# A change to a kernel

A Trainium2 kernel in raw Bass. Each change is traced through the code before it is run; then its result is given, and at the end why.

## The inputs

From the reference program:

~~~python
kernel_name = 'mk_flamingo_gated_d2_seqx_r8_ba0e2f'
~~~

The reference program's inputs, by name, type and shape:

~~~text
x: float32 [8, 56, 128]
ctx_1024: float32 [8, 1500, 128]
g_xattn: float32 [2]
g_ffn: float32 [2]
L0_ffn_w_q: float32 [128, 1024]
L0_ffn_keys: float32 [8, 32, 2, 64]
L0_ffn_w_down: float32 [8192, 128]
L0_ffn_w_up: float32 [8192, 128]
L1_xattn_Wq: float32 [128, 128]
L1_xattn_bq: float32 [128]
L1_xattn_Wk: float32 [128, 128]
L1_xattn_bk: float32 [128]
L1_xattn_Wv: float32 [128, 128]
L1_xattn_bv: float32 [128]
L1_xattn_Wo: float32 [128, 128]
L1_xattn_bo: float32 [128]
L1_ffn_W_router: float32 [128, 8]
L1_ffn_b_router: float32 [8]
L1_ffn_W1: float32 [8, 128, 512]
L1_ffn_b1: float32 [8, 512]
L1_ffn_W2: float32 [8, 512, 128]
L1_ffn_b2: float32 [8, 128]
~~~

## The kernel

This version passes the check below. Parts that the changes do not touch are left out, as marked.

~~~python
from contextlib import ExitStack
import concourse.bass as bass
from concourse import mybir
ALU = mybir.AluOpType
ACT = mybir.ActivationFunctionType
AX_X = mybir.AxisListType.X
F32 = mybir.dt.float32
BF16 = mybir.dt.bfloat16
F16 = mybir.dt.float16
I32 = mybir.dt.int32
U32 = mybir.dt.uint32
P = 128
BIG = 1.0e20
EPS = 1.0e-5
def view(ap, dims, offset=0):
    return bass.AP(tensor=ap.tensor, offset=ap.offset + offset, ap=[list(ap.ap[0])] + dims)
def build_gated_layers(nc, x_T, ctx_T, ctx_nat, g_xattn, g_ffn, weights, fold_w, w_tab, W1, W2, out):
    NB, NJ, D = out.shape
    NI = ctx_T.shape[1] // NB
    TOK = NB * NJ
    LB = P // NB
    C = 100
    NS = NI // C
    assert NS * C == NI and NS < LB and D == P
    BS = LB * (NJ + NS - 2)
    assert NI <= 2048
    STEPS = NJ + NS - 1
    PADJ = NS - 1
    JW = NJ + PADJ
    SLOT = C + 1
    OFF = float(NS * SLOT + 1)
    NEVER = 4096.0
    assert 2 * LB * SLOT - OFF <= 2048
    PIECE = 500
    NPIECE = NI // PIECE
    SPP = PIECE // C
    PAIRS = NB // 2
    UN = NPIECE * PAIRS
    J64 = P // 2
    SQ_RING, D_RING = 3, 3
    TB = 5
    NTB = STEPS // TB
    assert NTB * TB == STEPS
    KRING = 4
    STORES = 8
    FIRST_VALUE_HOP = 6
    DT_STEPS = PIECE // C
    NHK, NK = 8, 32
    FOLD = fold_w.shape[1] // 3 * 2
    NH = 16
    DH = D // NH
    HQ = NH * NJ
    NCH = -(-NI // P)
    VT, VTW = NH // 2, 2 * DH + 1
    VW = VT * VTW
    UNITS = NH // 2 * NPIECE
    PRODUCTS = ((0, 0), (1, 0), (2, 0), (0, 2), (0, 1), (1, 1))
    NPR = len(PRODUCTS) * 2 * DH
    KPIECE = 375
    KPB = NI // KPIECE
    NKP = NB * KPB
    KBANKS = (4, 5, 6, 7)
    KEYS_OF_CHUNK = [0, 1] + 7 * [3] + 5 * [2]
    KEY_STEPS = [range(sum(KEYS_OF_CHUNK[:k]), sum(KEYS_OF_CHUNK[:k + 1])) for k in range(NTB)]
    assert KPIECE * KPB == NI and KRING == len(KBANKS) and NKP == sum(KEYS_OF_CHUNK)
    MAXROW_AT = 10
    LEAD = 4
    DUE = [min(3 * (g + 1), 2 * (g + 1) + LEAD, (NB - 1) * UNITS) for g in range(NB * NCH)]
    assert all(DUE[b * NCH + MAXROW_AT - 1] >= (b + 1) * UNITS for b in range(NB - 1))
    NE, F = W1.shape[0], W1.shape[2]
    FC = F // P
    TT = TOK // 4
    CUT = 3 * TT
    LN_COLS = ((0, TOK),) + 3 * ((0, CUT), (CUT, TOK))
    LN_BANK = (0, 0, 7, 0, 3, 0, 3)
    PAIR_COLS = ((0, 2 * NJ), (2 * NJ, TOK))
    CODES = [(k * TB, TB) for k in range(NTB - 1)] + [(STEPS - TB, TB - 1), (STEPS - 1, 1)]
    NCODES = len(CODES)
    TILES = (range(3), range(3, 4))
    assert CUT % NJ == 0
    with ExitStack() as ctx:
        def sb(name, shape, dt=F32):
            return ctx.enter_context(nc.sbuf_tensor(name, shape, dt))
        def sem(name):
            return ctx.enter_context(nc.semaphore(name))
        banks = ctx.enter_context(nc.psum_tensor("banks", [P, 8, 512], F32))
        ps = [banks[:, i, :] for i in range(8)]
        ctxT = sb("ctxT", [P, NB * NI])
        N_DIST, N_NAT, N_JUMP, N_R = NB * BS + P, 4 * NS * D, NJ * C, (STEPS + 1) * SLOT
        arena = sb("arena", [P, N_DIST + N_NAT + N_JUMP + N_R])
# ... lines 91 to 94 left out
        N_B = TB * C
        NVALS = NCH * NB * VW + 32
        where = arena[:, NVALS:NVALS + STEPS * SLOT // 2].bitcast(F16)
        assert N_DIST <= NVALS and NVALS + STEPS * SLOT // 2 <= o_jump
        o_kq = o_jump
        KQW = -(-3 * KPIECE // 2)
# ... lines 101 to 105 left out
        NW = NS * D
        o_n1 = o_kq + 3 * KQW
        o_n0 = o_R + 2 * NS * 2 * NJ
        o_fold = o_R + N_R - FOLD - FOLD // 2
        assert o_n1 + 2 * NW <= o_R and o_n0 + NW <= o_fold
        nat = [arena[0:C, o:o + NW] for o in (o_n0, o_n1, o_n1 + NW)] + \
            [ctxT[0:C, i * NW:(i + 1) * NW] for i in range(NB - 3)]
        assert 8 * N_B + KQW <= 10 * N_B
        R = arena[:, o_R:]
# ... lines 115 to 123 left out
        taken = 0
        def later(rows, n, dt=F32):
            nonlocal taken
            words = n if dt == F32 else -(-n // 2)
            ap = work[0:rows, taken:taken + words]
            taken += words
            assert taken <= 10 * N_B + TB * SLOT
            return ap if dt == F32 else ap.bitcast(dt)
# ... lines 132 to 143 left out
        def weight(n):
            nonlocal at
            at += n
            return wts[:, at - n:at]
        Wk_sb, cols = weight(D), weight(3)
        Wq_sb, Wv_sb = weight(D), weight(D)
        WoAB = weight(2 * D).rearrange("p (a d) -> p a d", a=2)
        bvAB, Wr, b1s, b2s, brB = weight(2), weight(W1.shape[0]), weight(NE * F // P), weight(NE), weight(NE)[0:TT, :]
        assert at == weights.shape[1]
        key_parts = nc.dram_tensor("key_parts", (NB, 3, P, NI), BF16, kind="Internal").ap()
        G = 2 * DH
# ... lines 155 to 166 left out
        rowc21 = sb("rowc21", [C, NS])
        acc = sb("acc", [P, STEPS], F16)
        blk16 = sb("blk16", [P, P], F16)
        e_last = sb("e_last", [P, 1])
        ZW = STEPS + 1
        zt = mring[:, 0:NB * ZW].rearrange("p (b j) -> p b j", b=NB)
        hit_at = mring[:, NB * ZW:NB * ZW + 2 * SLOT]
        EB = work[0:C, 6 * N_B:6 * N_B + NB * ZW].rearrange("c (b j) -> c b j", b=NB)
        assert NB * ZW + 2 * SLOT <= 2 * N_B and NB * ZW <= 2 * N_B
        Pm = R[0:C, 0:2 * NS * 2 * NJ].rearrange("c (r s n) -> c r s n", r=2, s=NS)
        U = work[:, 8 * N_B:8 * N_B + NB // 2 * D].rearrange("p (t d) -> p t d", d=D)
        o_am = 8 * N_B + NB // 2 * D
        A_RING = 6
# ... lines 180 to 192 left out
        SUM_BANK = (6, 7, 5, 4)
# ... lines 194 to 209 left out
        KPW = NH // 2 * NI // 2
        kp_words = [ctxT[:, 0:KPW], ctxT[:, KPW:2 * KPW], arena[:, o_kp:o_kp + KPW]]
        KP = [w.bitcast(BF16).rearrange("p (m i) -> p m i", m=NH // 2) for w in kp_words]
        assert o_kp + 4 * NHK * 2 * D <= o_R + N_R and KPW <= 4 * NHK * 2 * D
        QP = arena[:, o_att + 2 * HQ:o_att + 6 * HQ].bitcast(BF16).rearrange(
# ... lines 215 to 217 left out
        QS = later(P, 3 * 2 * TOK, BF16).rearrange("p (x n) -> p x n", x=3)
# ... lines 219 to 223 left out
        both = arena[:, o_att + 6 * HQ:o_att + 6 * HQ + 8 * NJ]
# ... lines 225 to 231 left out
        OAB = QS.rearrange("p x n -> p (x n)").bitcast(F32)[:, 0:2 * TOK].rearrange("p (a n) -> p a n", a=2)
# ... lines 233 to 276 left out
        s_dtc = sem("distances_by_lane_copied")
# ... lines 278 to 285 left out
        s_z = sem("hops_placed")
# ... lines 287 to 297 left out
        s_kx = [sem(f"key_part_rounded{x}") for x in range(3)]
# ... lines 299 to 327 left out
        s_vp = sem("values_projected")
        s_vc = sem("values_copied")
# ... lines 330 to 361 left out
        def piece(a, u):
            n, g = u // PAIRS, u % PAIRS
            return a.rearrange("p (b i) -> p b i", b=NB)[:, 2 * g:2 * g + 2, n * PIECE:(n + 1) * PIECE]
        def rises_of(k):
            o = N_B - C if k == NCODES - 1 else 0
            return rises[:, o:o + CODES[k][1] * C]
        def left_of(k):
            return left_last[:, :] if k == NCODES - 1 else left[k % 2][:, 0:CODES[k][1] * C]
# ... lines 370 to 372 left out
        def _(sp):
            sp.dma_start(xT[:, :], x_T[:, :]).then_inc(s_x, 16)
            for u in range(UN):
                sp.dma_start(piece(ctxT, u), piece(ctx_T, u)).then_inc(s_ctx[u], 16)
            sp.dma_start(wts[:, :], weights[:, :]).then_inc(s_w, 16)
            def store_keys(n):
                sp.wait_ge(s_kx[2], n + 1)
                i = n % KPB * KPIECE
                sp.dma_start(key_parts[n // KPB, :, :, i:i + KPIECE].rearrange("x p i -> p x i"),
                             kq[n % STORES]).then_inc(s_kd[n % STORES], 16)
            for n in range(NKP):
                store_keys(n)
                if n in (4, 10):
                    b = 1 + n // 10
                    sp.wait_ge(s_turn, UN)
                    sp.dma_start(nat[b], ctx_nat[:, b, :, :].rearrange("c s d -> c (s d)")).then_inc(s_nat2[b], 16)
            sp.wait_ge(s_rise, NCODES)
            sp.dma_start(foldw, fold_w[:, :]).then_inc(s_wqT, 16)
            for b in (0, *range(3, NB)):
                if b >= 3:
                    sp.wait_ge(s_vp, NCH // 4 * -(-(b - 2) * NW // NI))
                sp.dma_start(nat[b], ctx_nat[:, b, :, :].rearrange("c s d -> c (s d)")).then_inc(s_nat2[b], 16)
            def load_key_parts(b):
                for c, (kx, _) in enumerate(PRODUCTS):
                    if b < 2 and c >= 2:
                        sp.wait_ge(s_kpl[b][c % 2], 16 * (c // 2))
                    sp.dma_start(KP[b % 3][c:NPR:len(PRODUCTS), :, :],
                                 key_parts[b, kx].rearrange("(m r) i -> r m i", r=2 * DH)
                                 ).then_inc(s_kpl[b % 3][c % 2], 16)
            for r in range(STORES):
                sp.wait_ge(s_kd[r], 16 * len(range(r, NKP, STORES)))
            sp.wait_ge(s_ex, NB // 2)
            for b in range(2):
# ... lines 406 to 408 left out
            for b in range(3, NB):
                sp.wait_ge(s_s2, NCH * (b - 2))
                load_key_parts(b)
            sp.wait_ge(s_s2, NCH * (NB - NB % 3))
            sp.dma_start(W1s, W1.rearrange("e d f -> d e f")).then_inc(s_w12, 16)
            sp.dma_start(W2s, W2.rearrange("e (c p) d -> p (e c) d", p=P)).then_inc(s_w12, 16)
# ... lines 415 to 419 left out
        def _(pool):
            n = 0
            def done(ins):
                nonlocal n
                n += 1
                ins.then_inc(s_pool, 1)
# ... lines 426 to 452 left out
            done2(nc.gpsimd.tensor_scalar(mku[:, :], mk2[:, :], -1.0, 1.0, ALU.mult, ALU.add))
            pool.wait_ge(s_dt, NTB)
            for r in range(STORES):
                pool.wait_ge(s_kd[r], 16 * len(range(r, NKP, STORES)))
            vt = vals[:, 0:NCH * NB * VW].rearrange("p (c g w) -> p c g w", g=VT, w=VTW)
            nc.gpsimd.memset(vt[:, :, :, 2 * DH], 1.0).then_inc(s_vz, 1)
            nc.gpsimd.memset(vals[:, NCH * NB * VW:], 0.0).then_inc(s_vz, 1)
            nc.gpsimd.memset(vt[:, NCH - 1::NCH, 0, 0:32 - VTW], 0.0).then_inc(s_vz, 1)
            pool.wait_ge(s_uT, 2)
            done2(nc.gpsimd.iota(kiota, [[0, 2 * NHK], [1, NK]], base=-NK, channel_multiplier=0,
# ... lines 463 to 469 left out
            selv = sel.rearrange("p (t m) -> p t m", m=32)
            done2(nc.gpsimd.affine_select(out=selv, in_=selv, compare_op=ALU.not_equal, fill=1.0, base=-2 * DH,
                                          pattern=[[-32, 4], [0, 32]], channel_multiplier=1))
            done2(nc.gpsimd.affine_select(out=identb, in_=identb, compare_op=ALU.not_equal, fill=1.0, base=0,
# ... lines 474 to 482 left out
            pool.wait_ge(s_ex, NB // 2)
            nc.gpsimd.memset(ctxT[NPR:P, 0:2 * KPW], 1.0 + 0x3F80 / 2.0 ** 23).then_inc(s_one, 1)
            pool.wait_ge(s_otok, 4)
            pool.wait_ge(s_one, 1)
# ... lines 487 to 497 left out
            def step(ins):
                nonlocal steps
                steps += 1
                ins.then_inc(s_nst, 1)
                pool.wait_ge(s_nst, steps)
# ... lines 503 to 520 left out
        def _(act):
# ... lines 522 to 525 left out
            def squares(u):
                act.wait_ge(s_ctx[u], 16)
                if u >= SQ_RING:
                    act.wait_ge(s_dot, u - SQ_RING + 1)
                nc.scalar.activation(sqT[:, u % SQ_RING, :, :], piece(ctxT, u), ACT.Square).then_inc(s_sq, 1)
            def dist_of(u):
                n, g = u // PAIRS, u % PAIRS
                act.wait_ge(s_turn, u + 1)
                nc.scalar.activation(view(dist[:, :], [[JW, SPP], [BS, 2], [1, NJ]], 2 * g * BS + n * SPP * JW + PADJ),
                                     view(ps[2 + 4 * (u % 2)][0:C, :], [[P, SPP], [J64, 2], [1, NJ]]), ACT.Sqrt
                                     ).then_inc(s_dist, 1)
# ... lines 537 to 543 left out
            def lane_distances(q):
                act.wait_ge(s_dt, q + 1)
                if q >= 2:
                    act.wait_ge(s_scan, DT_STEPS * (q - 1))
                nc.scalar.activation(dts[:, (q % 2) * PIECE:(q % 2 + 1) * PIECE], ps[q % 2][:, 0:PIECE],
                                     ACT.Copy).then_inc(s_dtc, 1)
            def key_step(n):
                if n < NKP:
                    act.wait_ge(s_kp, n + 1)
                    if n >= STORES:
                        act.wait_ge(s_kd[n % STORES], 16 * (n // STORES))
                    nc.scalar.activation(kq[n % STORES][:, 0, :], ps[KBANKS[n % KRING]][:, 0:KPIECE], ACT.Identity,
                                         bias=cols[:, 1:2]).then_inc(s_kx[0], 1)
                for x in (1, 2):
                    m = n - x
                    if 0 <= m < NKP:
                        act.wait_ge(s_kr[x - 1], m + 1)
                        nc.scalar.activation(kq[m % STORES][:, x, :], ps[KBANKS[m % KRING]][:, 0:KPIECE], ACT.Identity,
                                             bias=cols[:, 1:2]).then_inc(s_kx[x], 1)
            def rise_signs(k):
                act.wait_ge(s_rise, k + 1)
                if k >= 1:
                    act.wait_ge(s_nv, min(k, NTB - 1))
                nc.scalar.activation(rises_of(k), rise[k % 2][:, 0:CODES[k][1] * C], ACT.Sign).then_inc(s_sgn, 1)
            for u in range(UN):
                if u % PAIRS == 1 and u > 1:
                    lane_distances(u // PAIRS - 1)
                dist_of(u)
                if u + SQ_RING < UN:
                    squares(u + SQ_RING)
            lane_distances(2)
            rise_signs(0)
            act.wait_ge(s_w, 16)
            key_step(0)
            lane_distances(3)
            for k in range(2, NTB):
                for i in KEY_STEPS[k]:
                    key_step(i)
                    if i == KEY_STEPS[k][0]:
                        rise_signs(k - 1)
                if k + 2 < NTB:
                    lane_distances(k + 2)
            rise_signs(NTB - 1)
            rise_signs(NTB)
            for n in range(NKP, NKP + 2):
                key_step(n)
            act.wait_ge(s_small, 32)
            nc.scalar.activation(gt[:, :], g4[:, :], ACT.Tanh).then_inc(s_gate, 1)
            nc.scalar.activation(warm[:, :], epsc[:, :], ACT.Sqrt)
            act.wait_ge(s_vz, 3)
            for n in range(NCH // 4 * NB):
                b, i = n // (NCH // 4), n % (NCH // 4)
                act.wait_ge(s_vp, n + 1)
                tail = NI - (NCH - 1) * P if i == NCH // 4 - 1 else P
                for r, c0, c1 in ((P, 0, 4),) if tail == P else ((P, 0, 3), (tail, 3, 4)):
                    dst = vals[0:r, (b * NCH + 4 * i + c0) * VW:(b * NCH + 4 * i + c1) * VW].rearrange(
                        "p (c g w) -> p c g w", g=VT, w=VTW)
                    last = nc.scalar.activation(
                        dst[:, :, :, 0:2 * DH],
                        ps[4 + n % 4][0:r, c0 * D:c1 * D].rearrange("p (c g w) -> p c g w", g=VT, w=2 * DH),
                        ACT.Copy)
                last.then_inc(s_vc, 1)
            def path_starts(g):
                for s in range(NS):
                    i = g * NS + s
                    if i >= A_RING:
                        act.wait_ge(s_pm, i - A_RING + 1)
                    nc.scalar.activation(Am[:, i % A_RING, :].rearrange("c (b j) -> c b j", j=NJ),
                                         EB[:, 2 * g:2 * g + 2, s:s + NJ], ACT.Relu, scale=-1.0,
                                         bias=rowc21[:, s:s + 1]).then_inc(s_am, 1)
            def path_sums(g):
                act.wait_ge(s_ex, g + 1)
                for par in range(2):
                    nc.scalar.activation(U[64 * par:64 * par + NJ, g, :], ps[SUM_BANK[g]][64 * par:64 * par + NJ, 0:D],
                                         ACT.Copy).then_inc(s_u, 1)
            act.wait_ge(s_ebc, 2)
            path_starts(0)
            act.wait_ge(s_fold, 1)
            nc.scalar.activation(fold[:, :], ps[3], ACT.Copy).then_inc(s_fold_sb, 1)
            for g in range(1, NB // 2):
                path_starts(g)
            for g in range(NB // 2):
                path_sums(g)
            def deviation(k):
                lo, hi = LN_COLS[k]
                act.wait_ge(s_var, k + 2)
                nc.scalar.activation(rstd[:, lo:hi], ps[LN_BANK[k]][:, lo:hi], ACT.Sqrt, bias=epsc[:, 0:1]
                                     ).then_inc(s_std, 1)
            for part, tiles in enumerate(TILES):
                deviation(1 + part)
                act.wait_ge(s_xnk, part + 1)
                t0, t1 = tiles[0], tiles[-1] + 1
                nc.scalar.activation(x_tok[:, t0:t1, :], ps[4 + part][0:TT, t0 * D:t1 * D].rearrange(
                    "p (t d) -> p t d", d=D), ACT.Copy).then_inc(s_xnc, 1)
            def gelu(t):
                act.wait_ge(s_hcol, t + 1)
                nc.scalar.activation(hcol[:, t, :], hcol[:, t, :], ACT.Gelu).then_inc(s_gelu, 1)
            for t in range(4):
                gelu(t)
            deviation(3)
            deviation(4)
            def maxima_rows(b):
                act.wait_ge(s_nmt, b + 1)
                nc.scalar.activation(QP[NPR:NPR + 3, :, b, :], maxrows[b % 2], ACT.Copy).then_inc(s_nmc, 1)
            def head_sums(b):
                act.wait_ge(s_pv, NCH * (b + 1))
                if b >= 1:
                    act.wait_ge(s_ob, b)
                nc.scalar.activation(Osb.rearrange("p a m q -> p (a m q)"), ps[6 + b % 2][:, 0:4 * NJ], ACT.Copy
                                     ).then_inc(s_oc, 1)
            def denominators(b):
                act.wait_ge(s_den, b + 1)
                nc.scalar.activation(both[:, 4 * NJ:8 * NJ], ps[6 + b % 2][:, 256:256 + 4 * NJ], ACT.Copy
                                     ).then_inc(s_dnc, 1)
            def query_rows(half, m, bank):
                act.wait_ge(s_ql, half * NH // 2 + m + 1)
                nc.scalar.activation(QP[0:NPR, m, half * NB // 2:(half + 1) * NB // 2, :],
                                     ps[bank][0:NPR, 0:TOK].rearrange("p (b n) -> p b n", n=2 * NJ), ACT.Copy
                                     ).then_inc(s_qpa, 1)
# ... lines 663 to 667 left out
            for b in range(NB):
                for c in range(NCH):
                    if c == 4 and b >= 1:
                        denominators(b - 1)
                    g = b * NCH + c
                    rows = min(P, NI - c * P)
                    act.wait_ge(s_s2, g + 1)
                    if g >= 2:
                        act.wait_ge(s_pv, g - 1)
                    nc.scalar.activation(
                        Pt[0:rows, g % 2, :].rearrange("p (a n) -> p a n", a=2),
                        banks[0:rows, 2 + 2 * (g % 2):4 + 2 * (g % 2), 0:HQ // 2], ACT.Exp,
                        scale=float(DH) ** -0.5).then_inc(s_exp, 1)
                    if c == 1 and b >= 1:
                        head_sums(b - 1)
                    if c == MAXROW_AT and b + 1 < NB:
                        maxima_rows(b + 1)
            head_sums(NB - 1)
            deviation(5)
            deviation(6)
            def hidden(i):
                act.wait_ge(s_h, i + 1)
                if i >= 4:
                    act.wait_ge(s_yu, i - 3)
                nc.scalar.activation(hT[:, i % 4, :], ps[5 + i % 2][:, 0:TOK], ACT.Relu, bias=b1s[:, i:i + 1]
                                     ).then_inc(s_hc, 1)
# ... lines 694 to 715 left out
        def _(ve):
            n = 0
            def link(ins):
                nonlocal n
                n += 1
                ins.then_inc(s_dve, 1)
                ve.wait_ge(s_dve, n)
# ... lines 723 to 743 left out
            ve.wait_ge(s_lane32, 1)
            link(nc.vector.tensor_scalar(lane_i[:, :], pidx[:, :], DH, None, ALU.bitwise_and))
            link(nc.vector.tensor_copy(hm[:, 0:1], lane_i[:, :]))
            link(nc.vector.tensor_scalar(hm[:, 1:2], hm[:, 0:1], 0.0, None, ALU.is_gt))
# ... lines 748 to 753 left out
            def centre(k):
                lo, hi = LN_COLS[k]
                ve.wait_ge(s_mean, k + 2)
                link(nc.vector.tensor_tensor(xc[:, lo:hi], xT[:, lo:hi], ps[LN_BANK[k]][:, lo:hi], ALU.subtract))
                nc.vector.tensor_tensor(xsq[:, lo:hi], xc[:, lo:hi], xc[:, lo:hi], ALU.mult).then_inc(s_cen, 1)
            def scale(k):
                lo, hi = LN_COLS[k]
                ve.wait_ge(s_std, k + 2)
                link(nc.vector.reciprocal(rstd[:, lo:hi], rstd[:, lo:hi]))
                nc.vector.tensor_tensor(xnT[:, lo:hi], xc[:, lo:hi], rstd[:, lo:hi], ALU.mult).then_inc(s_xn, 1)
# ... lines 764 to 785 left out
            def d2_of(u):
                ve.wait_ge(s_dot, u + 1)
                if u >= D_RING:
                    ve.wait_ge(s_turn, u - D_RING + 1)
                g = u % PAIRS
                nc.vector.tensor_scalar(sd[:, u % D_RING, :], ps[4 + u % 2][:, 0:PIECE], bbc[:, g:g + 1], 0.0,
                                        ALU.add, ALU.max).then_inc(s_d2, 1)
            for u in range(PAIRS + 2):
                d2_of(u)
            def memory_layer():
                def add_alignment(part):
                    t0, t1 = TILES[part][0], TILES[part][-1] + 1
                    ve.wait_ge(s_uT, part + 1)
                    x4 = xT[:, :].rearrange("p (t a j) -> p t a j", a=2, j=NJ)[:, t0:t1, :, :]
                    nc.vector.scalar_tensor_tensor(
                        out=x4, in0=ps[(3, 6)[part]][:, :].rearrange("p (t a j) -> p t a j", a=2, j=64)[
                            :, t0:t1, :, 0:NJ], scalar=gt[:, 0:1], in1=x4, op0=ALU.mult, op1=ALU.add
                        ).then_inc(s_xr, 1)
                    ve.wait_ge(s_xr, part + 1)
# ... lines 805 to 837 left out
                def down(t):
                    ve.wait_ge(s_gath[t], 16 * NHK)
                    link(nc.vector.tensor_tensor(pr, gath[:, t, :, 0:D], x_tok[:, t, :].unsqueeze(1).broadcast_to(
                        [TT, NHK, D]), ALU.mult))
                    nc.vector.tensor_reduce(hcol[:, t, :], pr, AX_X, ALU.add).then_inc(s_hcol, 1)
                    ve.wait_ge(s_hcol, t + 1)
                def up(t):
                    ve.wait_ge(s_gelu, t + 1)
                    link(nc.vector.tensor_tensor(hcol[:, t, :], hcol[:, t, :], score[:, t, :], ALU.mult))
                    link(nc.vector.tensor_tensor(pr, gath[:, t, :, D:], hcol[:, t, :].unsqueeze(2).broadcast_to(
                        [TT, NHK, D]), ALU.mult))
                    nc.vector.tensor_reduce(x_tok[:, t, :], view(prod[0:TT, :], [[1, D], [D, NHK]]), AX_X, ALU.add
                                            ).then_inc(s_otok, 1)
                    ve.wait_ge(s_otok, t + 1)
                def add_memory(part):
                    lo, hi = LN_COLS[3 + part]
                    ve.wait_ge(s_oT, part + 1)
                    nc.vector.scalar_tensor_tensor(out=xT[:, lo:hi], in0=ps[(1, 6)[part]][:, lo:hi], scalar=gt[:, 2:3],
                                                   in1=xT[:, lo:hi], op0=ALU.mult, op1=ALU.add).then_inc(s_xr, 1)
                    ve.wait_ge(s_xr, 3 + part)
# ... lines 858 to 884 left out
                def reduce_scores(b, u):
                    k = b * UNITS + u
                    ve.wait_ge(s_s1, k + 1)
                    nc.vector.tensor_reduce(mx3[:, b % 2, u // NPIECE, u % NPIECE:u % NPIECE + 1],
                                            ps[k % (6 if b == 0 else 2)][0:2 * NJ, 0:PIECE], AX_X, ALU.max
                                            ).then_inc(s_mx, 1)
# ... lines 891 to 907 left out
                def invert(b):
                    ve.wait_ge(s_ndm, b + 1)
                    nc.vector.reciprocal(nd[:, 1, :], nd[:, 1, :]).then_inc(s_rcp, 1)
# ... lines 911 to 932 left out
                def chained(ins):
                    nonlocal n
                    n += 1
                    ins.then_inc(s_dve, 1)
# ... lines 937 to 950 left out
                def add_attention(part):
                    lo, hi = LN_COLS[5 + part]
                    ve.wait_ge(s_wo, part + 1)
                    link(nc.vector.tensor_scalar(xc[:, lo:hi], ps[1][:, lo:hi], cols[:, 2:3], None, ALU.add))
                    nc.vector.scalar_tensor_tensor(out=xT[:, lo:hi], in0=xc[:, lo:hi], scalar=gt[:, 1:2],
                                                   in1=xT[:, lo:hi], op0=ALU.mult, op1=ALU.add).then_inc(s_xr, 1)
                    ve.wait_ge(s_xr, 5 + part)
# ... lines 958 to 1015 left out
            def jump_inputs(k):
                t, n = CODES[k]
                nc.vector.tensor_tensor(three(left_of(k)), R_slot(t, n, 1, C), R_slot(t, n, 0, C), ALU.is_lt)
                nc.vector.tensor_tensor(three(rise[k % 2][:, 0:n * C]), R_slot(t + 1, n, 0, C),
                                        three(mring[:, t % (2 * TB) * C:(t % (2 * TB) + n) * C]), ALU.subtract
                                        ).then_inc(s_rise, 1)
            def rows_not_left(k):
                n = CODES[k][1]
                ve.wait_ge(s_sgn, k + 1)
                nc.vector.tensor_tensor(never[k % 2][:, 0:n * C], rises_of(k), left_of(k), ALU.is_lt
                                        ).then_inc(s_nv, 1)
            def jump_targets(k):
                t, n = CODES[k]
                ve.wait_ge(s_code, k + 1)
                nc.vector.tensor_tensor_scan(where[:, t * SLOT:(t + n) * SLOT], gate[:, 0:n * SLOT],
                                             ps[3 - k % 2][:, 0:n * SLOT], 0.0, ALU.add, ALU.max).then_inc(s_carry, 1)
            D2_AT = {1: (6,), 3: (7,), 5: (8, 9), 7: (10,), 8: (11,)}
            for t in range(STEPS):
# ... lines 1034 to 1040 left out
                if t % DT_STEPS == 0:
                    ve.wait_ge(s_dtc, t // DT_STEPS + 1)
                d = dts[:, (t % (2 * DT_STEPS)) * C:(t % (2 * DT_STEPS) + 1) * C]
                nc.vector.tensor_tensor_scan(view(R, [[1, C]], (t + 1) * SLOT + 1), m, d,
                                             R[:, (t + 1) * SLOT:(t + 1) * SLOT + 1], ALU.min, ALU.add
                                             ).then_inc(s_scan, 1)
                if t % TB == 0 and t >= 2 * TB:
                    rows_not_left(t // TB - 2)
                if t % TB == 1 and t >= TB:
                    jump_inputs(t // TB - 1)
                if t == STEPS - 2:
                    rows_not_left(NTB - 2)
                    ve.wait_ge(s_scan, t + 1)
                    ve.wait_ge(s_code, NTB - 2)
                    jump_inputs(NTB - 1)
                if t % TB == 4 and t >= 2 * TB:
                    jump_targets(t // TB - 2)
            ve.wait_ge(s_scan, STEPS)
            rows_not_left(NTB - 1)
            jump_inputs(NTB)
            jump_targets(NTB - 2)
            rows_not_left(NTB)
            jump_targets(NTB - 1)
            jump_targets(NTB)
            nc.vector.tensor_scalar(zt[:, :, 0:1], first[:, :].unsqueeze(2), -OFF, None, ALU.mult)
            ve.wait_ge(s_carry, NCODES)
            for t in range(STEPS - 1, 0, -1):
                if t < STEPS - 1:
                    ve.wait_ge(s_hop, STEPS - 1 - t)
                e = e_last[:, 0:1] if t == STEPS - 1 else ps[2][:, t:t + 1]
                nc.vector.scalar_tensor_tensor(
                    out=hit_at.rearrange("p (c k) -> p c k", k=2),
                    in0=twice[:, :].rearrange("p (c k) -> p c k", k=2), scalar=e,
                    in1=view(where, [[1, SLOT], [0, 2]], t * SLOT),
                    op0=ALU.is_equal, op1=ALU.mult, accum_out=acc[:, t - 1:t]).then_inc(s_hit, 1)
            ve.wait_ge(s_hop, STEPS - 1)
            nc.vector.tensor_tensor(
                zt[:, :, 1:STEPS], ps[2][:, 0:STEPS - 1].unsqueeze(1).broadcast_to([P, NB, STEPS - 1]),
                first[:, :].unsqueeze(2).broadcast_to([P, NB, STEPS - 1]), ALU.mult)
            nc.vector.tensor_scalar(zt[:, :, STEPS:ZW], first[:, :].unsqueeze(2), 2.0 * (NS * SLOT - 1) - OFF, None,
                                    ALU.mult).then_inc(s_z, 1)
            nc.vector.memset(U, 0.0)
# ... lines 1083 to 1088 left out
            for i in range(NB // 2 * NS):
                g, s = i // NS, i % NS
                if s == 0 and g >= 2:
                    ve.wait_ge(s_ex, g - 1)
                ve.wait_ge(s_am, i + 1)
                nc.vector.scalar_tensor_tensor(
                    out=Pm[:, g % 2, s, :].rearrange("c (b j) -> c b j", j=NJ),
                    in0=EB[:, 2 * g:2 * g + 2, s + 1:s + 1 + NJ], scalar=rowc2[:, s:s + 1],
                    in1=Am[:, i % A_RING, :].rearrange("c (b j) -> c b j", j=NJ), op0=ALU.is_ge, op1=ALU.min
                    ).then_inc(s_pm, 1)
            ve.wait_ge(s_gate, 1)
# ... lines 1100 to 1103 left out
        def _(pe):
            def mean_of(k):
                lo, hi = LN_COLS[k]
                nc.tensor.matmul(ps[LN_BANK[k]][:, lo:hi], meanw[:, :], xT[:, lo:hi], start=True, stop=True
                                 ).then_inc(s_mean, 1)
            def variance_of(k):
                lo, hi = LN_COLS[k]
                pe.wait_ge(s_cen, k + 3)
                nc.tensor.matmul(ps[LN_BANK[k]][:, lo:hi], meanw[:, :], xsq[:, lo:hi], start=True, stop=True
                                 ).then_inc(s_var, 1)
            def dots(u):
                n, g = u // PAIRS, u % PAIRS
                pe.wait_ge(s_ctx[u], 16)
                if u < 2:
                    pe.wait_ge(s_xm, u + 1)
                else:
                    pe.wait_ge(s_d2, u - 1)
                for h in range(2):
                    nc.tensor.matmul(ps[4 + u % 2][h * J64:(h + 1) * J64, 0:PIECE], xm2[:, 2 * g + h, :],
                                     piece(ctxT, u)[:, h, :], start=True, stop=False, skip_group_check=True)
                pe.wait_ge(s_sq, u + 1)
                for h in range(2):
                    last = nc.tensor.matmul(ps[4 + u % 2][h * J64:(h + 1) * J64, 0:PIECE], ones[:, 0:J64],
                                            sqT[:, u % SQ_RING, h, :], start=False, stop=True,
                                            skip_group_check=True)
                last.then_inc(s_dot, 1)
            def turn(u):
                pe.wait_ge(s_d2, u + 1)
                if u >= 2:
                    pe.wait_ge(s_dist, u - 1)
                for s in range(SPP):
                    last = nc.tensor.transpose(view(ps[2 + 4 * (u % 2)][0:C, :], [[1, P]], s * P),
                                               sd[:, u % D_RING, s * C:(s + 1) * C], ident[:, :])
                last.then_inc(s_turn, 1)
# ... lines 1138 to 1150 left out
            pe.wait_ge(s_pool, 9)
            pe.wait_ge(s_const, 3)
            def lane_columns(q):
                if q >= 2:
                    pe.wait_ge(s_dtc, q - 1)
                for i in range(DT_STEPS):
                    t = q * DT_STEPS + i
                    src = view(dist[:, :], [[JW - 1, P]], t + PADJ)
                    last = nc.tensor.transpose(ps[q % 2][:, i * C:(i + 1) * C], src, ident[0:C, 0:C])
                last.then_inc(s_dt, 1)
            def keys_of(n):
                if n >= KRING:
                    pe.wait_ge(s_kx[2], n - KRING + 1)
                nc.tensor.matmul(ps[KBANKS[n % KRING]][:, 0:KPIECE], Wk_sb[:, :],
                                 ctxT[:, n * KPIECE:(n + 1) * KPIECE], start=True, stop=False,
                                 skip_group_check=True).then_inc(s_kp, 1)
            def take_off(n, x):
                pe.wait_ge(s_kx[x], n + 1)
                nc.tensor.matmul(ps[KBANKS[n % KRING]][:, 0:KPIECE], minusb[:, :], kq[n % STORES][:, x, :],
                                 start=False, stop=(x == 1), skip_group_check=True).then_inc(s_kr[x], 1)
            def key_step(n):
                if n + 1 < NKP:
                    keys_of(n + 1)
                if n < NKP:
                    take_off(n, 0)
                if n >= 1:
                    take_off(n - 1, 1)
            def jump_codes(k):
                pe.wait_ge(s_nv, k + 1)
                if k >= 2:
                    pe.wait_ge(s_carry, k - 1)
                bank, n = ps[3 - k % 2], CODES[k][1]
                inner = view(bank, [[SLOT, n], [1, C]], 1)
                nc.tensor.matmul(bank[:, 0:n * SLOT], one16[:, :], steps16[:, 0:n * SLOT], start=True, stop=False,
                                 skip_group_check=True)
                nc.tensor.matmul(inner, one16[:, :], left_of(k), start=False, stop=False,
                                 skip_group_check=True)
                nc.tensor.matmul(inner, never16[:, :], never[k % 2][:, 0:n * C], start=False, stop=True,
                                 skip_group_check=True).then_inc(s_code, 1)
            for u in range(1, UN):
                dots(u)
                turn(u - 1)
                if u % PAIRS == 1 and u > 1:
                    pe.wait_ge(s_dist, u - 1)
                    lane_columns(u // PAIRS - 1)
            turn(UN - 1)
            pe.wait_ge(s_w, 16)
            pe.wait_ge(s_blk, 1)
            pe.wait_ge(s_dist, UN)
            lane_columns(2)
            keys_of(0)
            key_step(0)
            lane_columns(3)
            for k in range(2, NTB):
                for i in KEY_STEPS[k]:
                    key_step(i)
                    if i == KEY_STEPS[k][0]:
                        jump_codes(k - 2)
                if k + 2 < NTB:
                    lane_columns(k + 2)
            for k in range(NTB - 2, NCODES):
                jump_codes(k)
            key_step(NKP)
            def value(i):
                n, k = i // 4, i % 4
                b, c = i // NCH, i % NCH
                if k == 0 and n >= 4:
                    pe.wait_ge(s_vc, n - 3)
                rows = min(P, NI - c * P)
                last = nc.tensor.matmul(ps[4 + n % 4][0:rows, k * D:(k + 1) * D],
                                        ctxT[:, b * NI + c * P:b * NI + c * P + rows], Wv_sb, start=True, stop=True)
                if k == 3:
                    last.then_inc(s_vp, 1)
            values = 0
            for h in range(STEPS - 1):
                t = STEPS - 1 - h
                pe.wait_ge(s_hit, h + 1)
                nc.tensor.matmul(ps[2][:, t - 1:t], blk16[:, :], acc[:, t - 1:t], start=True, stop=True
                                 ).then_inc(s_hop, 1)
                if h == FIRST_VALUE_HOP:
                    pe.wait_ge(s_kx[2], NKP)
                due = max(0, h - FIRST_VALUE_HOP + 1) * NB * NCH // (STEPS - 1 - FIRST_VALUE_HOP)
                for i in range(values, due):
                    value(i)
                values = due
            assert values == NB * NCH
            pe.wait_ge(s_z, 1)
            for half in range(2):
                last = nc.tensor.matmul(ps[half][0:C, 0:NB // 2 * ZW], ones[:, 0:C],
                                        zt[:, half * NB // 2:(half + 1) * NB // 2, :].rearrange("p b j -> p (b j)"),
                                        start=True, stop=True)
            last.then_inc(s_eb, 1)
            pe.wait_ge(s_wqT, 16)
            for c in range(8):
                last = nc.tensor.matmul(ps[3][:, c * 2 * NK:(c + 1) * 2 * NK], wqT[:, c * P:(c + 1) * P],
                                        keyT[:, c * 2 * NK:(c + 1) * 2 * NK], start=True, stop=True)
            last.then_inc(s_fold, 1)
            pe.wait_ge(s_vc, NCH // 4 * NB)
            def sums(g, slabs):
                if slabs[0] == 0:
                    pe.wait_ge(s_pm, NS * (g + 1))
                    pe.wait_ge(s_nat2[2 * g], 16)
                    pe.wait_ge(s_nat2[2 * g + 1], 16)
                for s in slabs:
                    for par in range(2):
                        b = 2 * g + par
                        last = nc.tensor.matmul(ps[SUM_BANK[g]][64 * par:64 * par + NJ, 0:D],
                                                Pm[:, g % 2, s, par * NJ:(par + 1) * NJ],
                                                nat[b][:, s * D:(s + 1) * D],
                                                start=(s == 0), stop=(s == NS - 1), skip_group_check=True)
                if slabs[-1] == NS - 1:
                    last.then_inc(s_ex, 1)
            def sums_transposed(part):
                pe.wait_ge(s_u, 2 * (TILES[part][-1] + 1))
                for t in TILES[part]:
                    last = nc.tensor.transpose(ps[(3, 6)[part]][:, t * P:(t + 1) * P], U[:, t, :], ident[:, :])
                last.then_inc(s_uT, 1)
            def tokens(part):
                pe.wait_ge(s_xn, 1 + part)
                for t in TILES[part]:
                    nc.tensor.matmul(ps[t][0:TT, :], xnT[:, t * TT:(t + 1) * TT], fold[:, :],
                                     start=True, stop=True).then_inc(s_sim, 1)
                for t in TILES[part]:
                    last = nc.tensor.transpose(ps[4 + part][0:TT, t * D:(t + 1) * D], xnT[:, t * TT:(t + 1) * TT],
                                               ident[:, :])
                last.then_inc(s_xnk, 1)
            sums(0, range(NS))
# ... lines 1278 to 1307 left out
            def query_rows(half, m, bank):
                n0 = half * TOK
                for x in range(3):
                    last = nc.tensor.matmul(ps[bank][0:NPR, 0:TOK], picks[:, m, x, :], QS[:, x, n0:n0 + TOK],
                                            start=(x == 0), stop=(x == 2))
                last.then_inc(s_ql, 1)
# ... lines 1314 to 1321 left out
            def project_output(part):
                lo, hi = LN_COLS[5 + part]
                pe.wait_ge(s_ob, hi // NJ)
                for half in range(2):
                    last = nc.tensor.matmul(ps[1][:, lo:hi], WoAB[:, half, :], OAB[:, half, lo:hi],
                                            start=(half == 0), stop=(half == 1))
                last.then_inc(s_wo, 1)
# ... lines 1329 to 1342 left out
            def maxima_to_rows(b):
                pe.wait_ge(s_np, b + 1)
                if b >= 2:
                    pe.wait_ge(s_ob, b - 1)
                for pair in range(NH // 2):
                    last = nc.tensor.transpose(maxrows[b % 2][:, pair, :], npart[:, pair, :],
                                               identb[0:2 * NJ, 0:2 * NJ])
                last.then_inc(s_nmt, 1)
            def weigh_values(g):
                b, c = g // NCH, g % NCH
                rows = min(P, NI - c * P)
                pe.wait_ge(s_exp, g + 1)
                if c == 0 and b >= 2:
                    pe.wait_ge(s_ob, b - 1)
                for t in range(VT):
                    q, o = 32 * (t % 4), (t // 4) * 2 * NJ
                    v0 = (g * VT + t) * VTW
                    last = nc.tensor.matmul(ps[6 + b % 2][q:q + 32, o:o + 2 * NJ], vals[0:rows, v0:v0 + 32],
                                            Pt[0:rows, g % 2, 2 * t * NJ:2 * (t + 1) * NJ],
                                            start=(c == 0 and t < 4), stop=(c == NCH - 1),
                                            skip_group_check=True)
                last.then_inc(s_pv, 1)
# ... lines 1365 to 1373 left out
            for b in range(NB):
                pe.wait_ge(s_nmc, b + 1)
                for c in range(NCH):
                    g = b * NCH + c
                    rows = min(P, NI - c * P)
                    if g >= 2:
                        pe.wait_ge(s_exp, g - 1)
# ... lines 1381 to 1423 left out
            def hidden(i):
                e, c = i // FC, i % FC
                if i >= 2:
                    pe.wait_ge(s_hc, i - 1)
                nc.tensor.matmul(ps[5 + i % 2][:, 0:TOK], W1s[:, e, c * P:(c + 1) * P], xnT[:, :],
                                 start=True, stop=True).then_inc(s_h, 1)
            def output(i):
                e, c = i // FC, i % FC
                pe.wait_ge(s_hc, i + 1)
                if c == 0 and e >= 2:
                    pe.wait_ge(s_yc, e - 1)
                nc.tensor.matmul(ps[7 if e % 2 else 0][:, 0:TOK], W2s[:, i, :], hT[:, i % 4, :],
                                     start=(c == 0), stop=(c == FC - 1)).then_inc(s_yu, 1)
# ... lines 1437 to 1462 left out
_INS = ["x_T", "ctx_T", "ctx_nat", "g_xattn", "g_ffn", "weights", "fold_w", "w_tab", "L1_ffn_W1", "L1_ffn_W2"]
def laid_weights(inputs, np):
    v = lambda name: np.asarray(inputs["L1_" + name], np.float32)
    WoAB, bvAB = np.zeros((P, 2, P), np.float32), np.zeros((P, 2), np.float32)
    Wo, bv = v("xattn_Wo").reshape(2, 4, 16, P), v("xattn_bv").reshape(2, 4, 16)
    for half in range(2):
        for q in range(4):
            WoAB[32 * q:32 * q + 16, half], bvAB[32 * q:32 * q + 16, half] = Wo[half, q], bv[half, q]
    NE = v("ffn_b2").shape[0]
    return np.concatenate([
        v("xattn_Wk"), np.stack([v("xattn_bq"), v("xattn_bk"), v("xattn_bo")], axis=1), v("xattn_Wq"), v("xattn_Wv"),
        WoAB.reshape(P, -1), bvAB, v("ffn_W_router"), v("ffn_b1").reshape(NE, -1, P).transpose(2, 0, 1).reshape(P, -1),
        v("ffn_b2").T, np.tile(v("ffn_b_router"), (P, 1))], axis=1)
def laid_fold(inputs, np):
    keys = np.asarray(inputs["L0_ffn_keys"], np.float32)
    kt = np.zeros((2, 64, 2, 4, 2, 32), np.float32)
    for a in range(2):
        kt[a, :, :, :, a, :] = keys.reshape(4, 2, 32, 2, 64)[:, a].transpose(3, 2, 0, 1)
    wq = np.asarray(inputs["L0_ffn_w_q"]).reshape(P, -1, P).transpose(2, 1, 0)
    return np.concatenate([wq.reshape(P, -1), kt.reshape(P, -1)], axis=1)
def kernel(**inputs):
# ... lines 1484 to 1496 left out
    for name in _INS:
        a = np.ascontiguousarray(laid[name])
        arrays[f"in_{name}"] = a
        args.append(nc.dram_tensor(f"in_{name}", a.shape, mybir.dt.from_np(a.dtype), kind="ExternalInput").ap())
    shape = np.asarray(inputs["x"]).shape
    args.append(nc.dram_tensor("out_x", shape, mybir.dt.float32, kind="ExternalOutput").ap())
# ... lines 1503 to 1506 left out
~~~

## The check

Each version is built for the chip and then run in the instruction-level simulator with its race detector on. The run must end, and the outputs must be finite and agree with the reference within bounds. A version can fail by a data race, a semaphore race, a deadlock, NaN or inf, wrong values, a read of memory that it has not written, or a refusal by the build. The simulator fills memory that was never written with NaN and refuses most reads of bytes that still belong to an earlier tile.

## Change 1, to the kernel above

~~~diff
--- before.py
+++ after.py
@@ -43,7 +43,8 @@
     assert NTB * TB == STEPS
     KRING = 4
     STORES = 8
-    FIRST_VALUE_HOP = 6
+    VALUE_BANKS = (0, 1, 4, 5, 6, 7)
+    EARLY_VALUES = 16
     DT_STEPS = PIECE // C
     NHK, NK = 8, 32
     FOLD = fold_w.shape[1] // 3 * 2
@@ -600,7 +601,7 @@
                         "p (c g w) -> p c g w", g=VT, w=VTW)
                     last = nc.scalar.activation(
                         dst[:, :, :, 0:2 * DH],
-                        ps[4 + n % 4][0:r, c0 * D:c1 * D].rearrange("p (c g w) -> p c g w", g=VT, w=2 * DH),
+                        ps[VALUE_BANKS[n % 6]][0:r, c0 * D:c1 * D].rearrange("p (c g w) -> p c g w", g=VT, w=2 * DH),
                         ACT.Copy)
                 last.then_inc(s_vc, 1)
             def path_starts(g):
@@ -1187,6 +1188,16 @@
                                  skip_group_check=True)
                 nc.tensor.matmul(inner, never16[:, :], never[k % 2][:, 0:n * C], start=False, stop=True,
                                  skip_group_check=True).then_inc(s_code, 1)
+            def value(i):
+                n, k = i // 4, i % 4
+                b, c = i // NCH, i % NCH
+                if k == 0 and n >= 6:
+                    pe.wait_ge(s_vc, n - 5)
+                rows = min(P, NI - c * P)
+                last = nc.tensor.matmul(ps[VALUE_BANKS[n % 6]][0:rows, k * D:(k + 1) * D],
+                                        ctxT[:, b * NI + c * P:b * NI + c * P + rows], Wv_sb, start=True, stop=True)
+                if k == 3:
+                    last.then_inc(s_vp, 1)
             for u in range(1, UN):
                 dots(u)
                 turn(u - 1)
@@ -1208,28 +1219,31 @@
                         jump_codes(k - 2)
                 if k + 2 < NTB:
                     lane_columns(k + 2)
-            for k in range(NTB - 2, NCODES):
-                jump_codes(k)
+                if k >= NTB - 2:
+                    pe.wait_ge(s_dtc, k + 1)
+                    for i in range(4 * (k + 2 - NTB), 4 * (k + 3 - NTB)):
+                        value(i)
+            jump_codes(NTB - 2)
             key_step(NKP)
-            def value(i):
-                n, k = i // 4, i % 4
-                b, c = i // NCH, i % NCH
-                if k == 0 and n >= 4:
-                    pe.wait_ge(s_vc, n - 3)
-                rows = min(P, NI - c * P)
-                last = nc.tensor.matmul(ps[4 + n % 4][0:rows, k * D:(k + 1) * D],
-                                        ctxT[:, b * NI + c * P:b * NI + c * P + rows], Wv_sb, start=True, stop=True)
-                if k == 3:
-                    last.then_inc(s_vp, 1)
-            values = 0
+            pe.wait_ge(s_kx[2], NKP - 3)
+            for i in range(8, 12):
+                value(i)
+            jump_codes(NTB - 1)
+            pe.wait_ge(s_kx[2], NKP - 2)
+            for i in range(12, 14):
+                value(i)
+            jump_codes(NTB)
+            for i in range(14, EARLY_VALUES):
+                value(i)
+            values = EARLY_VALUES
             for h in range(STEPS - 1):
                 t = STEPS - 1 - h
                 pe.wait_ge(s_hit, h + 1)
                 nc.tensor.matmul(ps[2][:, t - 1:t], blk16[:, :], acc[:, t - 1:t], start=True, stop=True
                                  ).then_inc(s_hop, 1)
-                if h == FIRST_VALUE_HOP:
+                if h == 0:
                     pe.wait_ge(s_kx[2], NKP)
-                due = max(0, h - FIRST_VALUE_HOP + 1) * NB * NCH // (STEPS - 1 - FIRST_VALUE_HOP)
+                due = EARLY_VALUES + (h + 1) * (NB * NCH - EARLY_VALUES) // (STEPS - 1)
                 for i in range(values, due):
                     value(i)
                 values = due
~~~

### Trace

1. Hunks in order.
 - The constants drop FIRST_VALUE_HOP and add VALUE_BANKS = (0,1,4,5,6,7) and EARLY_VALUES = 16.
 - The ScalarE value copy reads `ps[VALUE_BANKS[n % 6]]` in place of `ps[4 + n % 4]`.
 - TensorE's `value(i)` moves up, writes the same six-bank ring, and waits `s_vc >= n - 5` from n = 6.
 - The TensorE chunk loop gains `s_dtc` waits and values 0-7 at k = NTB-2 and NTB-1. `jump_codes` for the last three codes are spread around `key_step(NKP)` and values 8-15, with `s_kx[2]` waits.
 - The hop loop waits `s_kx[2] >= NKP` at h = 0 and spreads the remaining values with a new `due`.

2. Sizes. KEYS_OF_CHUNK has 14 entries summing to 32, so NTB = 14, STEPS = 70 and NKP = 32. SUM_BANK has four entries for NB // 2, so NB = 8, KPB = 4, NI = 1500, NS = 15, NJ = 56, TOK = 448 and NCH = 12. There are 96 values in 24 groups, and NCODES = 15. KEY_STEPS[12] is 28, 29 and KEY_STEPS[13] is 30, 31.

3. Are banks 0 and 1 free for groups 0 and 1? `lane_columns(q)` writes `ps[q % 2]`, and the last two are q = 12 (bank 0) and q = 13 (bank 1), both issued by k = 11. At k = 12, `pe.wait_ge(s_dtc, 13)` covers ScalarE's copy of q = 12, and values 0-3 then write bank 0. At k = 13, `s_dtc >= 14` covers q = 13, and values 4-7 write bank 1. The entry to these banks is closed by those waits.

4. Can those waits stall? ScalarE's `lane_distances(13)` sits at its k = 11 and needs `s_scan >= 60`. VectorE reaches t = 59 with `s_dtc >= 12`, and its `jump_targets(9)` needs `s_code >= 10`, produced at TensorE's k = 11. `s_rise` and `s_sgn` for code 10 precede it in ScalarE's order. Neither wait closes a cycle.

5. Banks 4 and 5. Key 28 uses KBANKS[0] = 4, and its last reader raises `s_kx[2]` to 29 = NKP - 3. Values 8-11 (group 2, bank 4) follow that wait. Key 29 uses bank 5 and is released at 30 = NKP - 2, before values 12-15 (group 3). Keys 30 and 31 hold banks 6 and 7 until `s_kx[2] >= 32` at h = 0. The first due there is 16 + 80 // 69 = 17, so value 16 (group 4, bank 6) follows the wait. Every first use is closed.

6. Does moving `key_step(32)` ahead of `jump_codes(13)` create a cycle? It runs `take_off(31, 1)`, which waits `s_kx[1] >= 32`, from ScalarE's `key_step(32)` behind `rise_signs(13)` and `rise_signs(14)`. `rise_signs(13)` needs `s_rise >= 14` and `s_nv >= 13`, both given at t = 68, where VectorE's only TensorE wait is `s_code >= 12`, issued at k = 13. `rise_signs(14)` needs `s_rise >= 15`: VectorE runs `rows_not_left(13)` on `s_sgn >= 14`, then `jump_inputs(14)`, before `jump_targets(12)` asks for `s_code >= 13`. `jump_codes(12)` precedes `key_step(32)` anyway. The two `s_kr` waits in ScalarE's step 32 are met by TensorE's step 31. `jump_codes(13)` needs `s_nv >= 14` and `s_carry >= 12`; `jump_codes(14)` needs 15 and 13. All arrive.

7. Operand data for the early values. `ctxT` was awaited piece by piece in `dots`, and `Wv_sb` by `pe.wait_ge(s_w, 16)` ahead of the chunk loop. `nat[b]` for b >= 3 overwrites `ctxT` only after `s_vp` counts, which still rise in group order. The TensorE operands are SBUF to PSUM, with 128 columns at k*128, inside one bank.

8. Ring reuse. At n = 6 the wait is `s_vc >= 1`, so group 0 has been copied out of bank 0. At n = 14 it is 9, covering group 8 in the same bank (14 % 6 = 8 % 6 = 2). At n = 23 it is 18, covering group 17. Within the ring, each overwrite is ordered. The last due is 16 + 69*80 // 69 = 96, so the assertion `values == NB * NCH` holds.

9. Which groups are last in each bank? Groups 18 to 23 use banks 0, 1, 4, 5, 6, 7. The strongest `s_vc` wait in the value stream is 18, which covers groups 0-17 only. ScalarE's reads of group 18 in bank 0 and group 19 in bank 1 are therefore not yet ordered before TensorE's next instruction.

10. What comes next on TensorE? `pe.wait_ge(s_z, 1)`, then two matmuls into `ps[half][0:C, 0:NB // 2 * ZW]`, with `ones` against `zt`. NB // 2 * ZW = 4*71 = 284 columns, rows 0-99, of banks 0 and 1. Those bytes overlap the group 18 and 19 outputs that ScalarE reads across 512 columns.

11. Does `s_z` imply those reads? VectorE raises `s_z` after `s_hop >= 69`. In the hop loop VectorE waits only on `s_hop`, and TensorE on `s_hit`, on `s_kx[2]` at h = 0 and, in `value`, on `s_vc` up to 18. The older ScalarE counts that VectorE met (`s_dtc`, `s_sgn`) precede the value copies in ScalarE's order and say nothing of `s_vc` 19 or 20. The wait `pe.wait_ge(s_vc, NCH // 4 * NB)`, which is 24, stands after these matmuls and after the `fold` product in bank 3. The value ring formerly used banks 4-7, so that late wait was early enough for `sums`; now it comes too late for banks 0 and 1.

12. Is timing a shield? Group 18 holds values 72-75, complete near h = 51, and about 17 hops follow, so ScalarE usually may have finished. Nothing enforces it. The Trainium skill's PSUM page says two engines on one bank and quadrant at once raise a collision with wrong data, and asks for a semaphore guard per bank. Its overview says engines run in parallel and only semaphores order them.

13. Remaining places. Later `sums` in banks 6, 7, 5, 4 follow `s_vc >= 24`. Hops stay in bank 2 and codes in banks 2 and 3, outside the ring. `vals` is filled in the same order behind `s_vz`.

14. Forecast. No deadlock, unwritten read or build refusal follows from the printed lines. The fault is the pair of `zt` matmuls overwriting banks 0 and 1 with no ordering after ScalarE's copies of groups 18 and 19. That pair is unordered on every schedule, though an actual overlap needs ScalarE to lag. The race detector should report it as a data race on PSUM.

Verdict before the run: it fails with a data race (chance of passing: 12 in 100).

### Result

The version failed with a data race.

~~~text
PsumBankConflict: PSUM bank conflict (core 0): PE WRITE(banks) and the earlier Activation READ(banks) both use PSUM bank 0, partitions 0-31, and nothing orders them: the earlier instruction is Activation instruction #180 and engine PE is only synchronized with Activation instructions through #179.
Prior Instruction I-880 : ACT Activation wait:S[values_projected]>=19 out=[dt.float32@arena_set+9792:[[29411, 128], [17, 32], [1, 16]]] in=[dt.float32@banks_set:[[4096, 128], [1, 512]], 0, 1, 0] func=ActivationFunctionType.Copy  update:S[values_copied]++1
Current Instruction I-3981 :  PE Matmult wait:S[hops_placed]>=1 out=[dt.float32@banks_set:[[4096, 100], [1, 284]]] in=[dt.float32@work_set:[[5505, 128], [1, 284]], dt.float32@ones_set:[[128, 128], [1, 100]]] start_tensor_calc=True stop_tensor_calc=True tile_size=(128, 128) tile_position=(0, 0) 
~~~

## Trying a fix

Steps 9 to 11 found this fault: Activation instruction #180, waiting `values_projected>=19`, copies group 18 from bank 0, while the PE is synchronized only through #179. The `zt` matmuls need `s_vc >= 20` first, which also covers group 19 in bank 1.

~~~diff
--- before.py
+++ after.py
@@ -1249,4 +1249,5 @@
                 values = due
             assert values == NB * NCH
+            pe.wait_ge(s_vc, NCH // 4 * NB - 4)
             pe.wait_ge(s_z, 1)
             for half in range(2):
~~~

The count is 24 - 4 = 20, so both copies in banks 0 and 1 end before the `zt` matmuls overwrite them. Groups 20 to 23 sit in banks 4 to 7 and keep the later wait for 24. All 96 values are issued by then, and ScalarE's copies need nothing that follows, so no cycle appears. The remaining risk is a second conflict in left-out lines that this one hid. Chance of passing: 91 in 100.

The patched version passed the check.

The run confirms that the wait for 20 closes the reported pair and that nothing behind it fails in the check; the patched version was not run on a chip. It is a cure and adds little order: the two `zt` matmuls, and TensorE's instructions behind them, now wait for the copies of groups 18 and 19, and the rest of the change stays. The bank 1 half was not tested alone. No other printed place needs mending.

## Why change 1 failed

The deciding rule is that of the Trainium skill's PSUM page: two engines need a semaphore between them per bank and quadrant. In the passing kernel the value ring was `ps[4 + n % 4]`, and banks 0 and 1 were last read by `lane_distances`, whose copies VectorE's `s_dtc` waits put before `s_z`.

A chip could be harmed: simultaneous access raises a collision with wrong data, and a late copy would read overwritten bytes. That needs ScalarE to lag about 17 hops for group 18, or about 13 for group 19, whose values are complete near h = 55; neither was run.

The trace in hindsight. The forecast was right, by the real cause; steps 9 to 11 decided it and hold. They rest on printed lines. Steps 4 and 6 count VectorE's waits in its step loop, of which lines 1034 to 1040 are left out. The patched version keeps `key_step(NKP)` ahead of `jump_codes(NTB - 1)` and passed, so it bears out step 6's order, and it ran through the later places of step 13. The bank 1 half, group 19, is not in the message; it follows from the printed lines, but no run showed it alone. The lag estimate in step 12 was not run.

To carry over. When a PSUM ring is widened to banks that a later matmul writes, list the last group in each added bank and check that a wait, direct or through a chain of other engines' waits, orders its evacuation before that matmul, since the ring's own reuse waits stop one lap short.
